# Moving the iota comparison operand of the edge-walk one-hots and relation masks from SBUF into a spare part of a PSUM bank

A Trainium2 kernel in raw Bass, reviewed for correctness before it was run.

## The reference

~~~python
import numpy as np
import jax
import jax.numpy as jnp
def _softmax(x, axis=-1):
    return jax.nn.softmax(x, axis=axis)
def _gelu(x):
    return jax.nn.gelu(x, approximate=True)
def _silu(x):
    return jax.nn.silu(x)
def _sigmoid(x):
    return jax.nn.sigmoid(x)
def _layernorm(x, axis=-1, eps=1e-05):
    m = jnp.mean(x, axis=axis, keepdims=True)
    v = jnp.var(x, axis=axis, keepdims=True)
    return (x - m) / jnp.sqrt(v + eps)
def _scatter_add(tgt, idx, src, axis=0):
    return tgt.at[idx].add(src)
def _segment_sum(src, seg, n):
    return jax.ops.segment_sum(src, seg, n)
kernel_name = 'mk_gnn_preln_d2_gnn_r8_2c0e8a'
def setup_inputs(seed: int=0):
    np.random.seed(seed)
    _w = jnp.asarray
    def _rec_inputs():
        import jax
        import jax.numpy as jnp
        _gk = jax.random.key(seed)
        x = -0.0001126 + 1 * jax.random.normal(jax.random.fold_in(_gk, 1), (3750, 256), jnp.float32)
        _s = jax.random.randint(jax.random.fold_in(_gk, 2), (30000,), 0, 3750, jnp.int32)
        _d = jax.random.randint(jax.random.fold_in(_gk, 3), (30000,), 0, 3750, jnp.int32)
        _loop = jnp.arange(3750, dtype=jnp.int32)
        src = jnp.concatenate([_s, _d, _loop])
        dst = jnp.concatenate([_d, _s, _loop])
        _o = jnp.argsort(dst, stable=True)
        src = src[_o]
        dst = dst[_o]
        edge_type_8 = jax.random.randint(jax.random.fold_in(_gk, 13), (63750,), 0, 8, jnp.int32)
        return (x, src, dst, edge_type_8)
    x, src, dst, edge_type_8 = _rec_inputs()
    def _L0_gnn_setup():
        import jax, jax.numpy as jnp
        import numpy as np
        N_NODES = 3750
        N_EDGES = 60000
        IN_FEAT = 256
        OUT_FEAT = 256
        N_RELS = 8
        N_HEADS = 4
        HEAD_DIM = OUT_FEAT // N_HEADS
        LEAKY_SLOPE = 0.2
        key = jax.random.key(seed)
        ks = jax.random.split(key, 8)
        inputs = jax.random.normal(ks[0], (N_NODES, IN_FEAT), dtype=jnp.float32)
        conv_weights = jax.random.normal(ks[1], (N_RELS, N_HEADS, IN_FEAT, HEAD_DIM), dtype=jnp.float32) * (1.0 / np.sqrt(IN_FEAT))
        attn_l = jax.random.normal(ks[2], (N_RELS, N_HEADS, HEAD_DIM), dtype=jnp.float32) * 0.1
        attn_r = jax.random.normal(ks[3], (N_RELS, N_HEADS, HEAD_DIM), dtype=jnp.float32) * 0.1
        h_bias = jax.random.normal(ks[4], (OUT_FEAT,), dtype=jnp.float32) * 0.02
        edge_src = jax.random.randint(ks[5], (N_EDGES,), 0, N_NODES, dtype=jnp.int32)
        edge_dst = jax.random.randint(ks[6], (N_EDGES,), 0, N_NODES, dtype=jnp.int32)
        edge_type = jax.random.randint(ks[7], (N_EDGES,), 0, N_RELS, dtype=jnp.int32)
        return {'inputs': inputs, 'conv_weights': conv_weights, 'attn_l': attn_l, 'attn_r': attn_r, 'h_bias': h_bias, 'edge_src': edge_src, 'edge_dst': edge_dst, 'edge_type': edge_type}
    _L0_gnn_all = _L0_gnn_setup()
    _L0_gnn_in = {k: v for k, v in _L0_gnn_all.items() if k in ('conv_weights', 'attn_l', 'attn_r', 'h_bias')}
    del _L0_gnn_all
    def _L1_gnn_setup():
        import jax, jax.numpy as jnp
        import numpy as np
        N_NODES = 6250
        N_EDGES = 100000
        IN_CH = 256
        HID_CH = 256
        OUT_CH = 256
        N_LAYERS = 3
        key = jax.random.key(seed)
        ks = jax.random.split(key, 8)
        s_in = 1.0 / np.sqrt(IN_CH)
        s_h = 1.0 / np.sqrt(HID_CH)
        return {'x': jax.random.normal(ks[0], (N_NODES, IN_CH), dtype=jnp.float32), 'W_in': jax.random.normal(ks[1], (IN_CH, HID_CH), dtype=jnp.float32) * s_in, 'b_in': jnp.zeros((HID_CH,), dtype=jnp.float32), 'W_agg': jax.random.normal(ks[2], (N_LAYERS, HID_CH, HID_CH), dtype=jnp.float32) * s_h, 'W_self': jax.random.normal(ks[3], (N_LAYERS, HID_CH, HID_CH), dtype=jnp.float32) * s_h, 'b_hid': jnp.zeros((N_LAYERS, HID_CH), dtype=jnp.float32), 'W_out': jax.random.normal(ks[4], (HID_CH, OUT_CH), dtype=jnp.float32) * s_h, 'b_out': jnp.zeros((OUT_CH,), dtype=jnp.float32), 'edge_index': jax.random.randint(ks[5], (2, N_EDGES), 0, N_NODES, dtype=jnp.int64)}
    _L1_gnn_all = _L1_gnn_setup()
    _L1_gnn_in = {k: v for k, v in _L1_gnn_all.items() if k in ('W_in', 'b_in', 'W_agg', 'W_self', 'b_hid', 'W_out', 'b_out')}
    del _L1_gnn_all
    return {'x': x, 'src': src, 'dst': dst, 'edge_type_8': edge_type_8, 'L0_gnn_conv_weights': _L0_gnn_in['conv_weights'], 'L0_gnn_attn_l': _L0_gnn_in['attn_l'], 'L0_gnn_attn_r': _L0_gnn_in['attn_r'], 'L0_gnn_h_bias': _L0_gnn_in['h_bias'], 'L1_gnn_W_in': _L1_gnn_in['W_in'], 'L1_gnn_b_in': _L1_gnn_in['b_in'], 'L1_gnn_W_agg': _L1_gnn_in['W_agg'], 'L1_gnn_W_self': _L1_gnn_in['W_self'], 'L1_gnn_b_hid': _L1_gnn_in['b_hid'], 'L1_gnn_W_out': _L1_gnn_in['W_out'], 'L1_gnn_b_out': _L1_gnn_in['b_out']}
def reference(x, src, dst, edge_type_8, L0_gnn_conv_weights, L0_gnn_attn_l, L0_gnn_attn_r, L0_gnn_h_bias, L1_gnn_W_in, L1_gnn_b_in, L1_gnn_W_agg, L1_gnn_W_self, L1_gnn_b_hid, L1_gnn_W_out, L1_gnn_b_out):
    import jax
    import jax.numpy as jnp
    def _L0_gnn_ref(inputs, conv_weights, attn_l, attn_r, h_bias, edge_src, edge_dst, edge_type):
        import jax, jax.numpy as jnp
        import numpy as np
        N_NODES = 3750
        N_EDGES = 60000
        IN_FEAT = 256
        OUT_FEAT = 256
        N_RELS = 8
        N_HEADS = 4
        HEAD_DIM = OUT_FEAT // N_HEADS
        LEAKY_SLOPE = 0.2
        feat_all = jnp.einsum('ni,rhid->rnhd', inputs, conv_weights)
        feat_src_e = feat_all[edge_type, edge_src]
        feat_dst_e = feat_all[edge_type, edge_dst]
        el = jnp.sum(feat_src_e * attn_l[edge_type], axis=-1)
        er = jnp.sum(feat_dst_e * attn_r[edge_type], axis=-1)
        e = jax.nn.leaky_relu(el + er, negative_slope=LEAKY_SLOPE)
        m = jax.ops.segment_max(e, edge_dst, num_segments=N_NODES)
        ex = jnp.exp(e - m[edge_dst])
        denom = jax.ops.segment_sum(ex, edge_dst, num_segments=N_NODES)
        alpha = ex / denom[edge_dst]
        h = jax.ops.segment_sum(alpha[..., None] * feat_src_e, edge_dst, num_segments=N_NODES)
        h = h.reshape(N_NODES, OUT_FEAT) + h_bias
        return h
    def _L1_gnn_ref(x, W_in, b_in, W_agg, W_self, b_hid, W_out, b_out, edge_index):
        import jax, jax.numpy as jnp
        import numpy as np
        N_NODES = 6250
        N_EDGES = 100000
        IN_CH = 256
        HID_CH = 256
        OUT_CH = 256
        N_LAYERS = 3
        n = x.shape[0]
        dst = edge_index[0]
        src = edge_index[1]
        n_layers = W_agg.shape[0]
        h = x @ W_in + b_in
        deg = jax.ops.segment_sum(jnp.ones_like(dst, dtype=h.dtype), dst, num_segments=n)
        deg = jnp.maximum(deg, 1.0)[:, None]
        for l in range(n_layers):
            agg = jax.ops.segment_sum(h[src], dst, num_segments=n) / deg
            h = jax.nn.relu(agg @ W_agg[l] + h @ W_self[l] + b_hid[l])
        return h @ W_out + b_out
    edge_index = jnp.stack([src, dst])
    h = jnp.maximum(_layernorm(x, axis=-1), 0.0)
    x = x + _L0_gnn_ref(h, L0_gnn_conv_weights, L0_gnn_attn_l, L0_gnn_attn_r, L0_gnn_h_bias, src, dst, edge_type_8)
    h = jnp.maximum(_layernorm(x, axis=-1), 0.0)
    x = x + _L1_gnn_ref(h, L1_gnn_W_in, L1_gnn_b_in, L1_gnn_W_agg, L1_gnn_W_self, L1_gnn_b_hid, L1_gnn_W_out, L1_gnn_b_out, edge_index)
    return x
_drawn_inputs = setup_inputs
def setup_inputs(seed=0):
    import zlib
    import numpy as np
    out = dict(_drawn_inputs(seed))
    spreads = {'L1_gnn_b_in': (0.0, 0.1), 'L1_gnn_b_hid': (0.0, 0.1), 'L1_gnn_b_out': (0.0, 0.1)}
    factors = {'L0_gnn_h_bias': 3.257}
    for name, (base, spread) in spreads.items():
        noise = np.random.default_rng([zlib.crc32(name.encode()), seed]).standard_normal(out[name].shape)
        drawn = base * np.exp(spread * noise) if base else spread * noise
        out[name] = jnp.asarray(drawn.astype(out[name].dtype))
    for name, factor in factors.items():
        out[name] = (out[name] * factor).astype(out[name].dtype)
    return out
~~~

## The kernel before

This version passed the check below.

Parts that the change does not touch are left out, as marked.

~~~python
import concourse.bass as bass
from concourse import mybir
from collections import namedtuple
from contextlib import ExitStack, nullcontext
FP32 = mybir.dt.float32
BF16 = mybir.dt.bfloat16
F16 = mybir.dt.float16
I16 = mybir.dt.int16
I32 = mybir.dt.int32
ALU = mybir.AluOpType
ACT = mybir.ActivationFunctionType
AX = mybir.AxisListType
P = 128
N, E, F, R, H, D = 3750, 63750, 256, 8, 4, 64
LAYERS = 3
K2 = F // P
NBLK = (N + P - 1) // P
NC = 8
CW = 4 * P
NP = NC * CW
NTAB = (NBLK + 1) * P
RH = R * H
U, G = 12, 3
QT = 4
NQT = U // QT
UH = U * H
TB = U * G
ADDED = U
TURNS = -(-E // (P * TB))
TURNS_SORTED = -(-(E + ADDED * N) // (P * TB))
SUBS = TURNS * G
CT, CR = 7, 4
T = CT * P
NS = T // U
PADSRC = NBLK * P
FE = F + H
RW = FE
BIG = 1e30
EPS = 1e-5
SLOPE = 0.2
WK, CQ = 16, 512
NQ = P // WK
NREAL = -(-N // WK)
NTW = NBLK * P // WK
BLOCK_W = [NREAL * (b + 1) // NBLK - NREAL * b // NBLK for b in range(NBLK)]
ROWS = NTW * WK
TILES, TILES_SORTED = -(-E // P), -(-(E + ADDED * N) // (4 * P)) * 4
DEPTH = 3
RING = 8
GRAIN = 32
BBS = (4, 5, 6, 7)
KEPT_W = 4
EARLY = 10
OUTS = (0, 1, 7)
ERB, CHB = 2, 3
CHUNK_END = (6, 11, 17, 23, 28, 34, 40, SUBS - 1)
RM = H * (2 * U + U + 1)
MW = 3 * P
KB = 5
WLEN = 9604
Build = namedtuple("Build", "free pair evicted")
class Chain:
    def __init__(self, eng, sem, before=0):
        self.eng, self.sem, self.before, self.n = eng, sem, before, 0
    def link(self, ins):
        ins.then_inc(self.sem, 1)
        self.n += 1
        self.eng.wait_ge(self.sem, self.before + self.n)
def gnn_kernel(nc, x, src, dst, etype, conv_w, attn_l, attn_r, h_bias, w_in, b_in, w_agg, w_self,
               b_hid, w_out, b_out, out):
    ctx = ExitStack()
    with ctx:
        gat = ExitStack()
        def kept(name, shape, dt=FP32):
            return ctx.enter_context(nc.sbuf_tensor(name, shape, dt))
        def sb(name, shape, dt=FP32):
            return gat.enter_context(nc.sbuf_tensor(name, shape, dt))
        def dram(name, shape, dt=FP32):
            return nc.dram_tensor(name, shape, dt, kind="Internal").ap()
        names = {}
        phase_sems = []
        def sem(name):
            names[name] = names.get(name, 0) + 1
            s = nc.alloc_semaphore(f"{name}_{names[name]}")
            phase_sems.append(s)
            return s
        passed = nc.alloc_semaphore("passed")
        s_ga = [nc.alloc_semaphore(f"rows_gathered{g}") for g in range(G * NQT)]
        def end_phase():
# ... lines 90 to 94 left out
            for s in phase_sems:
                nc.release_semaphore(s)
# ... lines 97 to 113 left out
        PS = ctx.enter_context(nc.psum_tensor("PS", [P, 8, 512], FP32))
# ... lines 115 to 169 left out
        built = Build(*[nc.alloc_semaphore(a) for a in ("pair_free", "pair_ready", "window_evicted")])
        s_rel = nc.alloc_semaphore("codes_shifted")
        s_cl = [nc.alloc_semaphore(f"pairs_loaded{i}") for i in range(4)]
        FIRST_W = [sum(BLOCK_W[0:b]) for b in range(NBLK + 1)]
        pairs_in = work[:, 8192:8192 + NREAL * DEPTH * 2].rearrange("p (w t a) -> p w t a", w=NREAL, t=DEPTH)
        s_stored = [nc.alloc_semaphore(f"window_stored{i}") for i in range(KEPT_W)]
        def shift_codes(dve, b):
            first, many = FIRST_W[b], BLOCK_W[b]
            dve.wait_ge(s_cl[b % 4], loaded(b))
            dve.wait_ge(built.pair, first * DEPTH + 1)
            dve.tensor_tensor(rel[:, 0:many, :], pairs_in[:, first:first + many, :, 0],
                              win_f[:, first:first + many].unsqueeze(2).to_broadcast([P, many, DEPTH]), ALU.subtract
                              ).then_inc(s_rel, 1)
            dve.wait_ge(s_rel, b + 1)
        def window_dve(dve, w, k):
            dve.wait_ge(built.free, w * DEPTH + DEPTH)
            for j in range(DEPTH):
                s = (w * DEPTH + j) % RING
                dve.tensor_scalar(code[:, s, :], iota_c[:, 0:P], rel[:, k, j:j + 1], None, ALU.is_equal)
                dve.tensor_scalar(other[:, s, :], iota_c[:, :], pairs_in[:, w, j, 1:2], None, ALU.is_equal
                                  ).then_inc(built.pair, 1)
        def window_pe(pe, w):
            wait_past(pe, built.evicted, w + 1 - len(BBS))
            for j in range(DEPTH):
                s = (w * DEPTH + j) % RING
                pe.wait_ge(built.pair, w * DEPTH + (j + 2))
                pe.matmul(PS[:, BBS[w % len(BBS)], :], code[:, s, :], other[:, s, :], start=(j == 0), stop=(j == DEPTH - 1)
                          ).then_inc(built.free, 1)
        def window_act(act, w):
            act.wait_ge(built.free, w * DEPTH + (DEPTH + RING))
            wait_past(act, s_stored[w % KEPT_W], w // KEPT_W * 16)
            act.activation(counts[:, w % KEPT_W, :], PS[:, BBS[w % len(BBS)], :], ACT.Copy).then_inc(built.evicted, 1)
        def window_sp(sp, w):
            sp.wait_ge(built.evicted, w + 1)
            sp.dma_start(a_tab[w * P:(w + 1) * P, :], counts[:, w % KEPT_W, :]).then_inc(s_stored[w % KEPT_W], 16)
        def when(eng, flag):
# ... lines 206 to 222 left out
        s_ld, s_xl, s_at = [nc.alloc_semaphore(a) for a in ("vectors_loaded", "all_x_loaded", "weights_in")]
# ... lines 224 to 352 left out
        SW = -(-(E + ADDED * N) // (4 * P)) * 4
        EXTRA = P * SW - E
        head_rows, head_cols = divmod(EXTRA, SW)
        rec_tab = dram("rec_tab", [P * SW, 4])
        def sort_edges(flag, key_array, other_array):
# ... lines 358 to 370 left out
            s_sc = [nc.alloc_semaphore(f"scattered{i}_{flag}") for i in range(4)]
            STEPS = 8
# ... lines 373 to 589 left out
        PARTS_T = P // GRAIN
# ... lines 591 to 600 left out
        DUP = 14
        with nc.Block() as block:
# ... lines 603 to 698 left out
            def _(sp):
# ... lines 700 to 704 left out
                for buf, v in ((hb_b, h_bias), (bout_b, b_out)):
                    sp.dma_start(buf[:, :], v.rearrange("(o n) -> o n", o=1).to_broadcast([P, F])).then_inc(s_ld, 16)
                sp.dma_start(bin_c[:, :], b_in.rearrange("(k p) -> p k", p=P),
                             allow_slow_non_contiguous=True).then_inc(s_ld, 16)
# ... lines 709 to 712 left out
                for a, n in ((csx, U + 1), (cbx, U), (cnx, U)):
                    for h in range(H):
                        sp.dma_start(rm_tab[:, at:at + n].unsqueeze(0), a).then_inc(s_rw, 16)
                        at += n
                sp.wait_ge(s_rw, 16 * 3 * H)
# ... lines 718 to 738 left out
        with nc.Block() as block:
            @block.vector
            def _(dve):
# ... lines 742 to 748 left out
                def step(c, slot, first, last):
                    if not last:
                        ln_stats(dve, x_rows(c + 1), c + 1, 1 - slot, s_bs, s_vr)
                    if not first:
                        wait_past(dve, s_tp, c - 1)
                    ln_finish(dve, x_rows(c), c, slot, s_sd, s_rs, s_hn, hN[:, slot, :, :])
                    if not isinstance(c, int) or c > 1:
                        keep(c - 2, slot)
# ... lines 757 to 835 left out
        ring = work[:, 0:TB * RW].rearrange("p (s f) -> p s f", s=TB)
        onehot = stg[:, 0:U * P].rearrange("p (s n) -> p s n", s=U)
        onehotT = stg[:, U * P:2 * U * P]
        dst_b = stg[:, 3072:3072 + U * P // 2].bitcast(I16)
        x_first, mid, h0, hn_b = [stg[:, 3840 + 1024 * i:4864 + 1024 * i] for i in range(4)]
        xb = [x_first, side[:, 3584:4608]]
        hin = stg[:, 7936:7936 + 4 * RW].rearrange("p (b f) -> p b f", b=4)
        fout = stg[:, 7936:7936 + 2 * 2 * FE].rearrange("p (s r f) -> p s r f", s=2, r=2)
        b4 = lambda a: a.rearrange("p (b f) -> p b f", b=4)
        k2 = lambda a: a.rearrange("p (k n) -> p k n", k=K2)
        x1_rows = x1_tab.rearrange("(c b p) f -> c p b f", b=4, p=P)
        y_rows = y_tab.rearrange("(c b p) f -> c p b f", b=4, p=P)
        h_rows = h_tab.rearrange("(c b p) f -> c p b f", b=4, p=P)
        BOUND = PS[:, 5:7, :]
        LAST = N - (NC - 1) * CW - P
        hn = b4(hn_b)
        outs = sb("outs", [P, G, RW])
        dcol = sb("dcol", [P, G])
        er_win = sb("er_win", [P, RH])
        er_sel = sb("er_sel", [P, G, UH])
        tmask = sb("tmask", [P, U, R])
        tsel = sb("tsel", [P, U, R, H])
        sc = sb("sc", [P, UH])
        mk = sb("mk", [UH, MW])
        fw, bw, top, shifted = [sb(a, [UH, P]) for a in ("fw", "bw", "top", "shifted")]
        cd = sb("cd", [UH, 2])
        rm = sb("rm", [1, RM])
        cs_row, cb_row, cn_row = (rm[:, 0:H * (U + 1)], rm[:, H * (U + 1):H * (2 * U + 1)], rm[:, H * (2 * U + 1):RM])
        a_row, p_row = [sb(a, [1, H * (U + 1)]) for a in ("a_row", "p_row")]
        q_row, c_row, d_row = [sb(a, [1, UH]) for a in ("q_row", "c_row", "d_row")]
        fac_x, fac = sb("fac_x", [1, 2 * H]), sb("fac", [1, 2 * H])
        carried = sb("carried", [1, RW])
        pad_row = sb("pad_row", [1, FE])
        rden = sb("rden", [P, 4, H])
        V_PS, A_PS, F_PS = PS[0:UH, CHB, 0:P], PS[0:1, CHB, 128:128 + UH], PS[0:1, CHB, 176:176 + UH]
        CD_PS, BACK_PS, ROW_PS = PS[0:UH, CHB, 224:226], PS[:, CHB, 0:UH], PS[0:1, CHB, 226:226 + FE]
        by_head = lambda a: a.rearrange("p (h t) -> p h t", h=H)
        EXT = FE
        (s_fm, s_fe, s_hz, s_in, s_pr) = [nc.alloc_semaphore(a) for a in (
            "feat_summed", "feat_kept", "h_zeroed", "step_buffers_set", "pad_row_stored")]
        s_fs = [nc.alloc_semaphore(f"feat_stored{i}") for i in range(2)]
        (s_ix, s_gat, s_sa, s_sd, s_oh, s_db, s_ew, s_oT, s_er, s_sel, s_mk, s_c1, s_v, s_c2, s_r, s_c3, s_cd, s_c4,
         s_bk, s_ex, s_fx, s_rs, s_grp, s_ev, s_hs, s_kc, s_kp, s_dc) = [sem(a) for a in (
             "idx_ready", "quarter_summed", "quarters_scaled", "first_quarter_scaled", "onehots_ready", "dst_loaded",
             "er_window_loaded", "onehotT_ready", "er_ready", "er_selected", "masks_loaded", "scores_ready",
             "scores_turned", "rows_scanned", "ends_rowed", "carries_ready", "carries_turned", "shifted_ready",
             "shifted_turned", "weights_ready", "carry_factor_ready", "carried_ready", "group_summed", "group_kept",
             "group_stored", "chain_links", "select_links", "row_chosen")]
        (s_w, s_hl, s_sx, s_x1, s_xb, s_bs, s_vr, s_sd2, s_rs2, s_hn, s_t2, s_ht, s_wi, s_h0, s_t3, s_tb, s_st) = [sem(a) for a in (
             "weights_loaded", "h_loaded", "x1_stored", "x1_steps", "x1_biased", "stats_done", "var_ready",
             "std_done", "rstd_done", "hn_ready", "hn_turned", "ht_ready", "input_layer_summed", "h0_kept",
             "rows_summed", "rows_ready", "rows_stored")]
        def settle(eng, i):
            if not isinstance(i, int):
                eng.sem_inc(passed, 1)
        def num(i, j, per, plus):
            return i * (G * per) + (j * per + plus)
        def after(i, j, d):
            return i + (j + d) // G, (j + d) % G
        def ahead(i, j):
            return after(i, j, 3 if isinstance(i, int) else 2)
        def inside(i, j):
            return not isinstance(i, int) or i * G + j < SUBS
        X1_STEPS = 5
        s_xl = [sem(f"x_loaded{i}") for i in range(2)]
        def chunk(eng, c, turn):
            past, upto = [eng.value_load(cuts_i[0:1, c + j:c + j + 1], min_val=0, max_val=TURNS_SORTED) for j in range(2)]
            with eng.If(upto - past > 0):
                with eng.Fori(past, upto) as i:
                    turn(i)
            return upto
        def at(s):
            return s // G, s % G
        def walk(eng, step, part, begin):
            with when(eng, 3):
                begin(False)
                for s in range(SUBS):
                    step(s // G, s % G, last=(s == SUBS - 1))
# ... lines 914 to 926 left out
        with nc.Block() as block:
            @block.gpsimd
            def _(pool):
# ... lines 930 to 936 left out
                with when(pool, 3):
                    for s in range(SUBS):
                        i, j = at(s)
                        for q in range(NQT):
                            if s >= G:
                                pool.wait_ge(s_gat, num(i, j, NQT, q + 1 - (G - 1) * NQT))
                            for u in range(q * QT, (q + 1) * QT):
                                gather(j * U + u, s_ga[j * NQT + q], fidx_i[:, s * U + u:s * U + u + 1])
                with when(pool, 2):
                    n = turns_of(pool)
                    def gathers(i, j):
                        for q in range(NQT):
                            pool.wait_ge(s_ix, num(i, j, NQT, q + 1))
                            settle(pool, i)
                            for u in range(j * U + q * QT, j * U + (q + 1) * QT):
                                gather(u, s_ga[j * NQT + q], idx_ring[:, u:u + 1])
                    with pool.Fori(0, n) as i:
# ... lines 954 to 957 left out
            def _(act):
# ... lines 959 to 977 left out
                def weigh(i, j):
                    tiles = ring[:, j * U:(j + 1) * U, F:FE]
                    act.wait_ge(s_bk, num(i, j, 1, 1))
                    act.activation(tiles, by_head(BACK_PS).rearrange("p h t -> p t h"), ACT.Exp).then_inc(s_ex, 1)
                    act.activation(fac[:, 0:H], fac_x[:, 0:H], ACT.Exp).then_inc(s_fx, 1)
                def scale(i, j, q, half):
                    for u in range(half * QT // 2, (half + 1) * QT // 2):
                        s = j * U + q * QT + u
                        for h in range(H):
                            a = ring[:, s, h * D:(h + 1) * D]
# ... lines 988 to 990 left out
                def index(i, j, q):
                    act.wait_ge(s_gat, num(i, j, NQT, q + 1 + NQT))
                    act.sem_inc(passed, 1)
                    t = (j * NQT + q) * QT
                    act.copy(idx_ring[:, t:t + QT], fidx_i[:, bass.ds(num(i, j, U, G * U + q * QT), QT)]).then_inc(s_ix, 1)
                def keep(i, j):
                    act.wait_ge(s_grp, num(i, j, 1, 2))
                    act.wait_ge(s_hs, num(i, j, 16, 16))
                    act.activation(outs[:, j, 0:EXT], PS[:, OUTS[j], 0:EXT], ACT.Copy).then_inc(s_ev, 1)
                def step(i, j, last=False):
                    nxt = after(i, j, 1)
# ... lines 1002 to 1006 left out
                    if not last:
                        act.wait_ge(s_rs, num(i, j, 2, 2))
                        weigh(*nxt)
                    keep(i, j)
                    if not last:
                        act.wait_ge(s_ex, num(*nxt, 1, 2))
                        for half in range(2):
                            scale(*nxt, 1, half)
# ... lines 1015 to 1039 left out
                def begin(dynamic):
                    if dynamic:
                        for q in range(G * NQT):
                            act.copy(idx_ring[:, q * QT:(q + 1) * QT], fidx_i[:, q * QT:(q + 1) * QT]).then_inc(s_ix, 1)
                    weigh(0, 0)
                    act.wait_ge(s_ex, 2)
                    for half in range(2):
                        scale(0, 0, 1, half)
                walk(act, step, part, begin)
            @block.tensor
            def _(pe):
# ... lines 1051 to 1064 left out
                def er_of(i, j):
# ... lines 1066 to 1069 left out
                    for u in range(U):
                        mm = pe.matmul(PS[:, ERB, u * RH:(u + 1) * RH], onehotT[:, u * P:(u + 1) * P], er_win[:, :],
                                       start=True, stop=True)
                    mm.then_inc(s_er, 1)
                def turn_scores(i, j):
                    pe.wait_ge(s_c1, num(i, j, 1, 1))
                    pe.wait_ge(s_ex, num(i, j, 1, 1))
                    settle(pe, i)
                    pe.transpose(V_PS, sc[:, :], ident[:, :]).then_inc(s_v, 1)
# ... lines 1079 to 1088 left out
                def turn_back(i, j):
                    pe.wait_ge(s_c4, num(i, j, 1, 1))
                    settle(pe, i)
                    pe.transpose(BACK_PS, shifted[:, :], ident[0:UH, 0:UH]).then_inc(s_bk, 1)
                def old_row(i, j):
                    pe.wait_ge(s_ev, num(i, j, 1, 3))
                    if isinstance(i, int):
                        chosen = dsel[:, i * G + j:i * G + j + 1]
                    else:
                        pe.wait_ge(s_dc, num(i, j, 1, 1))
                        settle(pe, i)
                        chosen = dcol[:, j:j + 1]
                    pe.matmul(ROW_PS, chosen, outs[:, (j - 1) % G, 0:EXT],
                              start=True, stop=True).then_inc(s_cd, 1)
                def quarter_sum(i, j, q):
# ... lines 1104 to 1108 left out
                    if q == 0:
                        pe.wait_ge(s_ev, num(i, j, 1, 1))
                        settle(pe, i)
                    for u in range(QT):
                        t = q * QT + u
                        mm = pe.matmul(PS[:, OUTS[j], 0:EXT], onehot[:, t, :], ring[:, j * U + t, 0:EXT],
                                       start=(t == 0), stop=(t == U - 1), skip_group_check=True)
                    mm.then_inc(s_gat, 1)
                def step(i, j, last=False):
# ... lines 1118 to 1127 left out
                    quarter_sum(i, j, 2)
                    pe.wait_ge(s_rs, num(i, j, 2, 2))
                    settle(pe, i)
                    pe.matmul(PS[0:1, OUTS[j], 0:EXT], ones[0:1, 0:1], carried[:, 0:EXT], start=False, stop=True,
                              skip_group_check=True).then_inc(s_grp, 1)
                    if not last:
                        turn_back(*nxt)
# ... lines 1135 to 1165 left out
                    turn_carries(0, 0).then_inc(s_cd, 1)
                    turn_back(0, 0)
                    if not dynamic:
                        er_of(0, 2)
                pe.wait_ge(s_fe, 2 * 4 * NBLK)
                pe.wait_ge(built.evicted, NREAL)
                walk(pe, step, part, begin)
            @block.vector
            def _(dve):
                dve.memset(outs[:, :, :], 0.0).then_inc(s_in, 1)
                dve.memset(pad_row[:, 0:F], 0.0).then_inc(s_in, 1)
                dve.memset(pad_row[:, F:FE], -BIG).then_inc(s_in, 1)
                dve.memset(a_row[:, :], -BIG).then_inc(s_in, 1)
                dve.memset(d_row[:, :], -BIG).then_inc(s_in, 1)
                dve.memset(fac[:, :], 1.0).then_inc(s_in, 1)
                dve.wait_ge(s_in, 6)
                dve.sem_inc(built.free, RING)
                dve.sem_inc(built.pair, 1)
                dve.sem_inc(s_gat, NQT)
                for s in (s_er, s_sel, s_ex, s_grp):
                    dve.sem_inc(s, 1)
                dve.sem_inc(s_ev, G)
                dve.sem_inc(s_in, 1)
                w = 0
                for b in range(NBLK):
                    many = BLOCK_W[b]
                    shift_codes(dve, b)
                    for k in range(many):
                        window_dve(dve, w + k, k)
                    w += many
                tiles_of = lambda i, j, q, n: bass.ds(num(i, j, U, q * QT), n)
                def make_turned(i, j):
                    dve.wait_ge(s_db, num(i, j, 16, 16))
                    dve.wait_ge(s_er, num(i, j, 1, 1))
                    dve.tensor_scalar(onehotT, dst_b, nodeid[:, bass.ds(num(i, j, 1, 0), 1)], None, ALU.is_equal
                                      ).then_inc(s_oT, 1)
                def select(i, j):
                    c = Chain(dve, s_kp, num(i, j, 2, 0))
                    c.link(dve.tensor_tensor(
                        tmask[:, :, :], typ_t[:, tiles_of(i, j, 0, U)].unsqueeze(2).to_broadcast([P, U, R]),
                        iota_w[:, 0:R].unsqueeze(1).to_broadcast([P, U, R]), ALU.is_equal))
                    dve.wait_ge(s_er, num(i, j, 1, 2))
                    c.link(dve.tensor_tensor(tsel[:, :, :, :].rearrange("p u r h -> p (u r) h"),
                                             PS[:, ERB, 0:U * RH].rearrange("p (n h) -> p n h", h=H),
                                             tmask[:, :, :].rearrange("p u r -> p (u r)").unsqueeze(2)
                                             .to_broadcast([P, U * R, H]), ALU.mult))
                    dve.tensor_reduce(by_head(er_sel[:, j, :]).rearrange("p h t -> p t h"),
                                      tsel[:, :, :, :].rearrange("p u r h -> p u h r"), AX.X, ALU.add).then_inc(s_sel, 1)
                CHAIN = 12
                def score(i, j):
                    for q in range(NQT):
                        dve.wait_ge(s_ga[j * NQT + q], i * (16 * QT) + 16 * QT)
                    dve.wait_ge(s_sel, num(i, j, 1, 2))
                    er = by_head(er_sel[:, j, :]).rearrange("p h t -> p t h")
                    c = Chain(dve, s_kc, num(i, j, CHAIN, 0))
                    c.link(dve.tensor_tensor(by_head(sc[:, :]).rearrange("p h t -> p t h"),
                                             ring[:, j * U:(j + 1) * U, F:FE], er, ALU.add))
                    dve.scalar_tensor_tensor(sc[:, :], sc[:, :], SLOPE, sc[:, :], ALU.mult, ALU.max).then_inc(s_c1, 1)
                def scan(i, j):
                    dve.wait_ge(s_v, num(i, j, 1, 1))
                    dve.wait_ge(s_mk, num(i, j, 80, 80))
                    dve.tensor_tensor_scan(fw[:, :], mk[:, 0:P], V_PS, -BIG, ALU.add, ALU.max).then_inc(s_c2, 1)
                    dve.tensor_tensor_scan(bw[:, ::-1], mk[:, 1:P + 1][:, ::-1], V_PS[:, ::-1], -BIG, ALU.add, ALU.max
                                           ).then_inc(s_c2, 1)
                    dve.wait_ge(s_c2, num(i, j, 2, 2))
                    c = Chain(dve, s_kc, num(i, j, CHAIN, 1))
                    c.link(dve.tensor_tensor(top[:, :], fw[:, :], bw[:, :], ALU.max))
                def carry(i, j, first=False):
                    heads = lambda a: a[:, :].rearrange("p (h t) -> p h t", h=H)
                    dve.wait_ge(s_r, num(i, j, 1, 1))
                    if not first:
                        dve.wait_ge(s_fx, num(i, j, 1, 0))
                    c = Chain(dve, s_kc, num(i, j, CHAIN, 2))
                    c.link(dve.tensor_copy(heads(a_row)[:, :, 1:U + 1], by_head(A_PS)))
                    c.link(dve.tensor_tensor_scan(p_row[:, :], cs_row, a_row[:, :], -BIG, ALU.add, ALU.max))
                    c.link(dve.tensor_tensor_scan(q_row[:, ::-1], cb_row[:, ::-1], F_PS[:, ::-1], -BIG, ALU.add, ALU.max))
                    c.link(dve.tensor_tensor(heads(c_row), heads(p_row)[:, :, 0:U], by_head(cn_row), ALU.add))
                    dve.tensor_tensor(heads(d_row)[:, :, 0:U - 1], heads(q_row)[:, :, 1:U], by_head(cn_row)[:, :, 1:U],
                                      ALU.add).then_inc(s_c3, 1)
                    c.link(dve.tensor_tensor(fac_x[:, H:2 * H], heads(q_row)[:, :, 0], heads(c_row)[:, :, 0], ALU.max))
                    c.link(dve.tensor_tensor(fac_x[:, 0:H], heads(c_row)[:, :, 0], fac_x[:, H:2 * H], ALU.subtract))
                    c.link(dve.tensor_copy(heads(a_row)[:, :, 0], heads(p_row)[:, :, U]))
                def bring(i, j):
                    dve.wait_ge(s_fx, num(i, j, 1, 1))
                    dve.wait_ge(s_grp, num(i, j, 1, 1))
                    dve.tensor_tensor(carried[:, 0:F].rearrange("p (h d) -> p h d", h=H),
                                      ROW_PS[:, 0:F].rearrange("p (h d) -> p h d", h=H),
                                      fac[:, 0:H].unsqueeze(2).to_broadcast([1, H, D]), ALU.mult).then_inc(s_rs, 1)
                    dve.tensor_tensor(carried[:, F:EXT], ROW_PS[:, F:EXT], fac[:, 0:H], ALU.mult).then_inc(s_rs, 1)
                def shift(i, j, now=None):
                    dve.wait_ge(s_cd, num(i, j, 1, 1))
                    if now:
                        bring(*now)
                    c = Chain(dve, s_kc, num(i, j, CHAIN, 9))
                    c.link(dve.tensor_copy(cd[:, :], CD_PS))
                    c.link(dve.scalar_tensor_tensor(top[:, :], mk[:, P:2 * P], cd[:, 0:1], top[:, :], ALU.add, ALU.max))
                    c.link(dve.scalar_tensor_tensor(top[:, :], mk[:, 2 * P:MW], cd[:, 1:2], top[:, :], ALU.add, ALU.max))
                    dve.tensor_tensor(shifted[:, :], V_PS, top[:, :], ALU.subtract).then_inc(s_c4, 1)
                def onehots(i, j, q):
                    dve.wait_ge(s_gat, num(i, j, NQT, q + 1))
                    dve.tensor_tensor(
                        onehot[:, q * QT:(q + 1) * QT, :], iota_w[:, :].unsqueeze(1).to_broadcast([P, QT, P]),
                        dstloc[:, tiles_of(i, j, q, QT)].unsqueeze(2).to_broadcast([P, QT, P]), ALU.is_equal
                    ).then_inc(s_oh, 1)
                def scale(i, j):
                    dve.wait_ge(s_ex, num(i, j, 1, 2))
                    tiles = slice(j * U, j * U + QT)
                    rows = ring[:, tiles, 0:F].rearrange("p u (h d) -> p u h d", h=H)
                    dve.tensor_tensor(rows, rows, ring[:, tiles, F:FE].unsqueeze(3).to_broadcast([P, QT, H, D]), ALU.mult
                                      ).then_inc(s_sd, 1)
                def step(i, j, last=False):
                    nxt, then, far = after(i, j, 1), after(i, j, 2), ahead(i, j)
                    if not isinstance(i, int):
                        dve.tensor_copy(dcol[:, j:j + 1], dsel[:, bass.ds(num(i, j, 1, 0), 1)]).then_inc(s_dc, 1)
                    if not last:
                        score(*nxt)
                    onehots(i, j, NQT - 1)
                    if not last:
                        scan(*nxt)
                    if isinstance(i, int) and inside(*then):
                        select(*then)
                    if inside(*far):
                        make_turned(*far)
                    if not last:
                        carry(*nxt)
                        onehots(*nxt, 0)
                        shift(*nxt, now=(i, j))
                        onehots(*nxt, 1)
                    else:
                        dve.wait_ge(s_cd, num(*nxt, 1, 1))
                        bring(i, j)
                    if not last:
# ... lines 1298 to 1300 left out
                def part(c):
# ... lines 1302 to 1309 left out
                    heads = hin[:, :, 0:F].rearrange("p b (h d) -> p b h d", h=H)
                    k.link(dve.tensor_tensor(heads, heads, rden[:, :, 0:H].unsqueeze(3).to_broadcast([P, 4, H, D]), ALU.mult))
                    k.link(dve.tensor_tensor(b4(xc), b4(xc), hb_b[:, :].unsqueeze(1).to_broadcast([P, 4, F]), ALU.add))
                    k.link(dve.tensor_tensor(b4(xc), b4(xc), hin[:, :, 0:F], ALU.add))
                    rows = lambda b: b4(xc)[:, b, :]
# ... lines 1315 to 1317 left out
                    dve.wait_ge(s_hn, 4 * c + 4)
                    dve.tensor_tensor(b4(xc), b4(xc), bout_b[:, :].unsqueeze(1).to_broadcast([P, 4, F]), ALU.add
                                      ).then_inc(s_xb, 1)
                def begin(dynamic):
# ... lines 1322 to 1335 left out
            def _(sp):
# ... lines 1337 to 1347 left out
                for b in range(NBLK):
# ... lines 1349 to 1353 left out
                    if b < NC * 3 and b % 3 == 1:
                        at_row = b // 3 * CW
                        sp.dma_start(h_tab[at_row:at_row + CW, :].rearrange("(b p) f -> p b f", p=P),
                                     outs[:, 0:1, :].to_broadcast([P, 4, RW])).then_inc(s_hz, 16)
                    if b in (24, 26):
                        load_x((b - 24) // 2)
                    if b == 28:
                        sp.dma_start(a_tab[NREAL * P:NTW * P, :].rearrange("(w p) c -> p w c", p=P),
                                     outs[:, 0:1, 0:CQ // 2].bitcast(F16).to_broadcast([P, NTW - NREAL, CQ])
                                     ).then_inc(s_hz, 16)
                sp.wait_ge(s_hz, 16 * (NC + 1))
                sp.sem_inc(s_hs, 16 * G)
                sp.sem_inc(s_tb, 1)
                sp.sem_inc(s_st, 16)
# ... lines 1368 to 1371 left out
                def load_dst(i, j):
                    wait_past(sp, s_oT, num(i, j, 1, 0))
                    settle(sp, i)
                    sp.dma_start(dst_b, dst_tab.rearrange("(o c) p j -> o (c p j)", o=1)[
                        :, bass.ds(num(i, j, U * P, 0), U * P)].to_broadcast([P, U * P])).then_inc(s_db, 16)
                def load_er(i, j):
                    sp.wait_ge(s_er, num(i, j, 1, 1))
# ... lines 1379 to 1387 left out
                def store_group(i, j):
                    sp.wait_ge(s_ev, num(i, j, 1, 4))
                    settle(sp, i)
                    sp.wait_ge(s_hs, num(i, j, 16, 16 * G))
                    settle(sp, i)
                    sp.dma_start(h_tab[bass.ds(base_of(i, j), P), :], outs[:, j, :]).then_inc(s_hs, 16)
                def load_h(c, stores):
                    sp.wait_ge(s_hs, stores)
                    settle(sp, stores)
                    wait_past(sp, s_x1, X1_STEPS * c)
# ... lines 1398 to 1468 left out
                for k in range(KEPT_W):
                    sp.wait_ge(s_stored[k], 16 * ((NREAL + KEPT_W - 1 - k) // KEPT_W))
        end_phase()
        again = Build(*[sem(a) for a in ("pair_free", "pair_ready", "window_evicted")])
        s_rt, s_as, s_rs = sem("rest_taken"), sem("counts_stored"), sem("rest_stored")
        REAL = NTW
# ... lines 1475 to 1482 left out
        with nc.Block() as block:
            @block.vector
            def _(dve):
                with when(dve, 1):
# ... lines 1487 to 1489 left out
                    with dve.Fori(0, REAL) as w:
                        first, upto = pairs_of(dve, w)
                        lo = dve.value_load(lo_i[0:1, bass.ds(w, 1)], min_val=0, max_val=T - 1)
                        with dve.Fori(first, upto) as p:
# ... lines 1494 to 1497 left out
                            dve.tensor_scalar(ring_slot(other, p), iota_c[:, :], col_t[:, bass.ds(t, 1)], None,
                                              ALU.is_equal).then_inc(again.pair, 1)
                        dve.wait_ge(again.evicted, w + 2)
                        dve.wait_ge(s_rs, w * 16 + 16)
                        dve.tensor_tensor(counts[:, 1, :], PS[:, BBS[0], :], counts[:, 0, :], ALU.subtract
                                          ).then_inc(s_rt, 1)
            @block.tensor
            def _(pe):
                with when(pe, 1):
                    with pe.Fori(0, REAL) as w:
# ... lines 1508 to 1513 left out
                        with pe.If(upto - first - 1 > 0):
                            with pe.Fori(first + 1, upto) as p:
                                pair(p, False)
                        pe.wait_ge(again.evicted, w + 2)
                        pe.wait_ge(s_rt, w + 2)
                        pe.sem_inc(passed, 1)
            @block.scalar
            def _(act):
                with when(act, 1):
                    with act.Fori(0, REAL) as w:
                        upto = pairs_of(act, w)[1]
                        act.wait_ge(again.free, upto + RING)
                        act.wait_ge(s_as, w * 16 + 16)
                        act.activation(counts[:, 0, :], PS[:, BBS[0], :], ACT.Copy).then_inc(again.evicted, 1)
            @block.sync
            def _(sp):
                with when(sp, 1):
                    sp.sem_inc(s_as, 16)
                    sp.sem_inc(s_rs, 16)
                    with sp.Fori(0, REAL) as w:
                        sp.wait_ge(again.evicted, w + 2)
                        sp.dma_start(a_tab[bass.ds(w * P, P), :], counts[:, 0, :]).then_inc(s_as, 16)
                        sp.wait_ge(s_rt, w + 2)
                        sp.dma_start(res_tab[bass.ds(w * P, P), :], counts[:, 1, :]).then_inc(s_rs, 16)
                    sp.wait_ge(s_as, REAL * 16 + 16)
                    sp.wait_ge(s_rs, REAL * 16 + 16)
        end_phase()
        gat.close()
        NU = LAYERS * NQ
        cols_of = [min(CQ, N - u * CQ) for u in range(NQ)]
        blocks_of = [-(-n // P) for n in cols_of]
        PARTS = NBLK // KB
        SLOTS = 3
# ... lines 1547 to 1551 left out
        TAIL = N - (NBLK - 1) * P
# ... lines 1553 to 1555 left out
        SUMS = lambda ug, n: PS[:, 2 * (ug % 3):2 * (ug % 3) + 2, 0:n]
        DEGREES = lambda ug, n: PS[:, 2 * ((ug + 2) % 3), 0:n]
# ... lines 1558 to 1570 left out
        with nc.Block() as block:
# ... lines 1572 to 1720 left out
            def _(dve):
# ... lines 1722 to 1752 left out
                for ug in range(NU):
# ... lines 1754 to 1764 left out
                    dve.tensor_tensor(mean[:, :, 0:n], SUMS(ug, n),
                                      rdeg[:, u, 0:n].unsqueeze(1).to_broadcast([P, K2, n]), ALU.mult).then_inc(s_mean, 1)
                    dve.wait_ge(s_mean, ug + 1)
                    dve.wait_ge(s_self, ug + 1)
# ... lines 1769 to 1784 left out
_INS = ["x", "src", "dst", "edge_type_8", "L0_gnn_conv_weights", "L0_gnn_attn_l", "L0_gnn_attn_r",
        "L0_gnn_h_bias", "L1_gnn_W_in", "L1_gnn_b_in", "L1_gnn_W_agg", "L1_gnn_W_self", "L1_gnn_b_hid",
        "L1_gnn_W_out", "L1_gnn_b_out"]
def kernel(**inputs):
# ... lines 1789 to 1794 left out
    for name in _INS:
        a = _np.ascontiguousarray(inputs[name])
        arrays[f"in_{name}"] = a
        args.append(nc.dram_tensor(f"in_{name}", a.shape, _mybir.dt.from_np(a.dtype), kind="ExternalInput").ap())
    args.append(nc.dram_tensor("out_0", (N, F), _mybir.dt.float32, kind="ExternalOutput").ap())
# ... lines 1800 to 1803 left out
~~~

## The change

During the edge walk, the Vector engine builds `onehot` and `tmask` by comparing an iota against per-edge columns, and both operands come from SBUF. The change copies `iota_w` once into the last 128 columns of bank `ERB`, which the relation scores leave free, and uses that copy as the iota operand. Each comparison then has only one SBUF input, so it should no longer compete with GpSimd for the shared SBUF read interface while GpSimd issues gathers. A new semaphore, `psum_constants_set`, orders the copy before its first use.

~~~diff
--- before.py
+++ after.py
@@ -866,22 +866,24 @@
         fac_x, fac = sb("fac_x", [1, 2 * H]), sb("fac", [1, 2 * H])
         carried = sb("carried", [1, RW])
         pad_row = sb("pad_row", [1, FE])
         rden = sb("rden", [P, 4, H])
+        IOTA_PS = PS[:, ERB, 384:384 + P]
         V_PS, A_PS, F_PS = PS[0:UH, CHB, 0:P], PS[0:1, CHB, 128:128 + UH], PS[0:1, CHB, 176:176 + UH]
         CD_PS, BACK_PS, ROW_PS = PS[0:UH, CHB, 224:226], PS[:, CHB, 0:UH], PS[0:1, CHB, 226:226 + FE]
         by_head = lambda a: a.rearrange("p (h t) -> p h t", h=H)
         EXT = FE
         (s_fm, s_fe, s_hz, s_in, s_pr) = [nc.alloc_semaphore(a) for a in (
             "feat_summed", "feat_kept", "h_zeroed", "step_buffers_set", "pad_row_stored")]
         s_fs = [nc.alloc_semaphore(f"feat_stored{i}") for i in range(2)]
         (s_ix, s_gat, s_sa, s_sd, s_oh, s_db, s_ew, s_oT, s_er, s_sel, s_mk, s_c1, s_v, s_c2, s_r, s_c3, s_cd, s_c4,
-         s_bk, s_ex, s_fx, s_rs, s_grp, s_ev, s_hs, s_kc, s_kp, s_dc) = [sem(a) for a in (
+         s_bk, s_ex, s_fx, s_rs, s_grp, s_ev, s_hs, s_kc, s_kp, s_dc, s_ip) = [sem(a) for a in (
              "idx_ready", "quarter_summed", "quarters_scaled", "first_quarter_scaled", "onehots_ready", "dst_loaded",
              "er_window_loaded", "onehotT_ready", "er_ready", "er_selected", "masks_loaded", "scores_ready",
              "scores_turned", "rows_scanned", "ends_rowed", "carries_ready", "carries_turned", "shifted_ready",
              "shifted_turned", "weights_ready", "carry_factor_ready", "carried_ready", "group_summed", "group_kept",
-             "group_stored", "chain_links", "select_links", "row_chosen")]
+             "group_stored", "chain_links", "select_links", "row_chosen",
+             "psum_constants_set")]
         (s_w, s_hl, s_sx, s_x1, s_xb, s_bs, s_vr, s_sd2, s_rs2, s_hn, s_t2, s_ht, s_wi, s_h0, s_t3, s_tb, s_st) = [sem(a) for a in (
              "weights_loaded", "h_loaded", "x1_stored", "x1_steps", "x1_biased", "stats_done", "var_ready",
              "std_done", "rstd_done", "hn_ready", "hn_turned", "ht_ready", "input_layer_summed", "h0_kept",
              "rows_summed", "rows_ready", "rows_stored")]
@@ -1192,8 +1194,11 @@
                     shift_codes(dve, b)
                     for k in range(many):
                         window_dve(dve, w + k, k)
                     w += many
+                dve.wait_ge(built.evicted, NREAL)
+                dve.tensor_copy(IOTA_PS, iota_w[:, :]).then_inc(s_ip, 1)
+                dve.wait_ge(s_ip, 1)
                 tiles_of = lambda i, j, q, n: bass.ds(num(i, j, U, q * QT), n)
                 def make_turned(i, j):
                     dve.wait_ge(s_db, num(i, j, 16, 16))
                     dve.wait_ge(s_er, num(i, j, 1, 1))
@@ -1202,9 +1207,9 @@
                 def select(i, j):
                     c = Chain(dve, s_kp, num(i, j, 2, 0))
                     c.link(dve.tensor_tensor(
                         tmask[:, :, :], typ_t[:, tiles_of(i, j, 0, U)].unsqueeze(2).to_broadcast([P, U, R]),
-                        iota_w[:, 0:R].unsqueeze(1).to_broadcast([P, U, R]), ALU.is_equal))
+                        IOTA_PS[:, 0:R].unsqueeze(1).to_broadcast([P, U, R]), ALU.is_equal))
                     dve.wait_ge(s_er, num(i, j, 1, 2))
                     c.link(dve.tensor_tensor(tsel[:, :, :, :].rearrange("p u r h -> p (u r) h"),
                                              PS[:, ERB, 0:U * RH].rearrange("p (n h) -> p n h", h=H),
                                              tmask[:, :, :].rearrange("p u r -> p (u r)").unsqueeze(2)
@@ -1263,9 +1268,9 @@
                     dve.tensor_tensor(shifted[:, :], V_PS, top[:, :], ALU.subtract).then_inc(s_c4, 1)
                 def onehots(i, j, q):
                     dve.wait_ge(s_gat, num(i, j, NQT, q + 1))
                     dve.tensor_tensor(
-                        onehot[:, q * QT:(q + 1) * QT, :], iota_w[:, :].unsqueeze(1).to_broadcast([P, QT, P]),
+                        onehot[:, q * QT:(q + 1) * QT, :], IOTA_PS.unsqueeze(1).to_broadcast([P, QT, P]),
                         dstloc[:, tiles_of(i, j, q, QT)].unsqueeze(2).to_broadcast([P, QT, P]), ALU.is_equal
                     ).then_inc(s_oh, 1)
                 def scale(i, j):
                     dve.wait_ge(s_ex, num(i, j, 1, 2))
~~~

## The check

The check is the build for the chip, then a run in the instruction-level simulator with its race detector on. The run must end, and the outputs must be finite and agree with the reference within bounds. The ways it can end:

A. it passes
B. a data race: two accesses to the same memory (SBUF, PSUM or DRAM) that nothing orders, a PSUM bank conflict among them
C. a semaphore race: a wait that different increments can meet, or an increment or clear that is not ordered with a wait and can change what the wait sees
D. deadlock or hang: instructions wait on each other for ever, whether the build finds the cycle, the simulator stops, or the run times out
E. NaN or inf turns up in an output or on the way
F. wrong values: finite, but they differ from the reference by more than the check allows
G. a read of memory that was never written or still holds another tile's data, or an access out of bounds
H. the build refuses the kernel: no space, an operand or instruction that the hardware rules do not allow, or a check of the builder such as low-precision accumulation
I. the chip stops the program with an error

## The review, before the run

**Layout.** `RH` = 8·4 = 32 and `U` = 12, so `er_of` writes columns 0..383 of bank 2. `IOTA_PS = PS[:, ERB, 384:384 + P]` takes columns 384..511. The bytes are disjoint and end exactly at the 512-column bank limit.

**Written bits.** Each `er_of` matmul has `start=True`, which clears written bits across the whole bank but not data. The iota survives, and no matmul accumulates onto it.

**Operands.** The copy writes fp32 to PSUM, which is legal. `onehots` and the mask in `select` each have one PSUM and one SBUF input, never two from PSUM. Integers 0..127 are exact, so values and shapes are unchanged.

**New semaphore.** `s_ip` gets one increment and one wait for 1, outside any loop. No cycle is added: `built.evicted` reaches `NREAL` without anything later on the Vector engine.

**First writes.** The copy waits for `built.evicted >= NREAL`, but not for `s_fe`, which the Tensor engine also waits for. If the feature pass uses bank 2, safety rests on ScalarE's program order in omitted lines. The first `er_of` must follow `make_turned`, which follows the copy, so that side is ordered.

**Bank sharing during the walk (least trust).** Before the change, bank `ERB` had one writer, `er_of` on the Tensor engine, and one reader, the `tsel` product in `select`. `s_er` and `s_sel` made them take turns. The iota now makes every `onehots` call and the first instruction of `select` read the same bank. The Trainium skill's PSUM page says that two engines on one bank and quadrant collide even at disjoint columns. Disjoint bytes are therefore no protection; the accesses need a semaphore between them.

Trace static step s on the Vector engine:
- `select` of s+2.
- `make_turned` of s+3, which increments `s_oT`.
- `carry` of s+1.
- `onehots(s+1, 0)`.
- `shift` of s+1, whose last instruction increments `s_c4`.
- `onehots(s+1, 1)`.
- In the next step, `score`, then `onehots(s+1, 2)`.

The scores for s+3 must be produced after `s_oT` of s+3 and before `select` of s+3 passes `s_er`. All three `onehots` calls for s+1 lie inside that interval.

On the Tensor engine, the visible prologue runs `turn_back(0, 0)` and then `er_of(0, 2)`. The matching place in step s is after `turn_back(*nxt)`, giving `er_of` of s+3; those lines are omitted. `turn_back` waits for `s_c4`, so it starts as `onehots(s+1, 1)` starts. Twelve matmuls into bank 2 follow while the Vector engine streams 4·128 = 512 elements per partition out of bank 2.

The waits do not separate them:
- `onehots` waits only for `s_gat >= 3·step + q + 1`. The count starts at `NQT` = 3, so this means the previous step's same quarter has been summed. It says nothing about `er_of`.
- What `er_of` needs of the Vector engine (the turned one-hot, the previous selection) comes from instructions before these `onehots`. `s_oh` is waited for only in `quarter_sum`, and the `quarter_sum` calls that use these one-hots come later.
- `onehots(s+1, 2)` needs `quarter_sum(s, 2)`, which precedes `turn_back` and hence `er_of`. It is equally unordered.

The mask in `select` is exposed too: its iota read stands before `dve.wait_ge(s_er, num(i, j, 1, 2))`, the wait that proves the matmuls finished. Most likely: Only an `er_of` placed before the row-end transposes that feed `s_r` would close this, and the prologue argues against that.

The pattern repeats for nearly all 51 static steps, so the race detector should report a Tensor write against a Vector read of bank 2. Values in the simulator would probably be right, since no bytes overlap. A repair would order each iota read against `er_of`, or put the iota in a bank the Tensor engine does not write during the walk.

Chances: A 8%, B 84%, C 1%, D 1%, E 1%, F 2%, G 1%, H 2%, I 0%.

Forecast: B.

## The result

The version failed with a data race.

~~~text
PsumBankConflict: PSUM bank conflict (core 0): PE WRITE(PS) and the earlier DVE READ(PS) both use PSUM bank 2, partitions 0-31, and nothing orders them: the earlier instruction is DVE instruction #1674 and engine PE is only synchronized with DVE instructions through #1673. Two engines may not access one 2048-byte PSUM bank within the same 32-partition quadrant at the same time, reads included and whether or not their bytes overlap (here partitions 0-127 on DVE and 0-127 on PE): the bank is one single-ported RAM per partition and the hardware does not arbitrate. On trn2 the NEFF runs to completion and NRT reports TRAINIUM_NC_ERROR_TYPE_PSUM_COLLISION (NRT_EXEC_COMPLETED_WITH_ERR, code 1004), a colliding read can return corrupted data and a colliding Activation or DVE write is mostly dropped; measured for every pairing of a PE write, an Activation read or write and a DVE read or write in one block, clean across quadrants and across banks. Order the two with a semaphore wait, or put them on different banks. (neuron-cc's scheduler fences such pairs, in a pass concourse does not run; Tile serializes the accesses to each PSUM bank.)
Prior Instruction I-18444 : DVE TensorTensor out=[dt.float32@tmask_set:[[96, 128], [1, 96]]] in=[dt.float16@typ_t_set:[[896, 128], [1, 12], [0, 8]], dt.float32@PS_set+1408:[[4096, 128], [0, 12], [1, 8]]] op=AluOpType.is_equal  update:S[select_links_1]++1
Current Instruction I-11950 :  PE Matmult wait:S[er_selected_1]>=1 out=[dt.float32@PS_set+1024:[[4096, 128], [1, 32]]] in=[dt.float32@er_win_set:[[32, 128], [1, 32]], dt.float32@stg_set+1536:[[9216, 128], [1, 128]]] start_tensor_calc=True stop_tensor_calc=True tile_size=(128, 128) tile_position=(0, 0) 
~~~

## The repair

A later version passed the same check. Against the failing version:

~~~diff
--- before.py
+++ after.py
@@ -861,19 +861,19 @@
         cd = sb("cd", [UH, 2])
         rm = sb("rm", [1, RM])
         cs_row, cb_row, cn_row = (rm[:, 0:H * (U + 1)], rm[:, H * (U + 1):H * (2 * U + 1)], rm[:, H * (2 * U + 1):RM])
         a_row, p_row = [sb(a, [1, H * (U + 1)]) for a in ("a_row", "p_row")]
         q_row, c_row, d_row = [sb(a, [1, UH]) for a in ("q_row", "c_row", "d_row")]
         fac_x, fac = sb("fac_x", [1, 2 * H]), sb("fac", [1, 2 * H])
         carried = sb("carried", [1, RW])
         pad_row = sb("pad_row", [1, FE])
         rden = sb("rden", [P, 4, H])
-        IOTA_PS = PS[:, ERB, 384:384 + P]
+        IOTA_PS = PS[:, 4, 0:P]
         V_PS, A_PS, F_PS = PS[0:UH, CHB, 0:P], PS[0:1, CHB, 128:128 + UH], PS[0:1, CHB, 176:176 + UH]
         CD_PS, BACK_PS, ROW_PS = PS[0:UH, CHB, 224:226], PS[:, CHB, 0:UH], PS[0:1, CHB, 226:226 + FE]
         by_head = lambda a: a.rearrange("p (h t) -> p h t", h=H)
         EXT = FE
         (s_fm, s_fe, s_hz, s_in, s_pr) = [nc.alloc_semaphore(a) for a in (
             "feat_summed", "feat_kept", "h_zeroed", "step_buffers_set", "pad_row_stored")]
         s_fs = [nc.alloc_semaphore(f"feat_stored{i}") for i in range(2)]
         (s_ix, s_gat, s_sa, s_sd, s_oh, s_db, s_ew, s_oT, s_er, s_sel, s_mk, s_c1, s_v, s_c2, s_r, s_c3, s_cd, s_c4,
          s_bk, s_ex, s_fx, s_rs, s_grp, s_ev, s_hs, s_kc, s_kp, s_dc, s_ip) = [sem(a) for a in (
@@ -1202,19 +1202,19 @@
                 def make_turned(i, j):
                     dve.wait_ge(s_db, num(i, j, 16, 16))
                     dve.wait_ge(s_er, num(i, j, 1, 1))
                     dve.tensor_scalar(onehotT, dst_b, nodeid[:, bass.ds(num(i, j, 1, 0), 1)], None, ALU.is_equal
                                       ).then_inc(s_oT, 1)
                 def select(i, j):
                     c = Chain(dve, s_kp, num(i, j, 2, 0))
                     c.link(dve.tensor_tensor(
                         tmask[:, :, :], typ_t[:, tiles_of(i, j, 0, U)].unsqueeze(2).to_broadcast([P, U, R]),
-                        IOTA_PS[:, 0:R].unsqueeze(1).to_broadcast([P, U, R]), ALU.is_equal))
+                        iota_w[:, 0:R].unsqueeze(1).to_broadcast([P, U, R]), ALU.is_equal))
                     dve.wait_ge(s_er, num(i, j, 1, 2))
                     c.link(dve.tensor_tensor(tsel[:, :, :, :].rearrange("p u r h -> p (u r) h"),
                                              PS[:, ERB, 0:U * RH].rearrange("p (n h) -> p n h", h=H),
                                              tmask[:, :, :].rearrange("p u r -> p (u r)").unsqueeze(2)
                                              .to_broadcast([P, U * R, H]), ALU.mult))
                     dve.tensor_reduce(by_head(er_sel[:, j, :]).rearrange("p h t -> p t h"),
                                       tsel[:, :, :, :].rearrange("p u r h -> p u h r"), AX.X, ALU.add).then_inc(s_sel, 1)
                 CHAIN = 12
                 def score(i, j):
~~~

## Which parts matter

Each of these was run through the same check:

- only the part of the repair at lines 870 to 870 (from `IOTA_PS = PS[:, ERB, 384:384 + P]`) of the failing version: passed the check
- only the part of the repair at lines 1211 to 1211 (from `IOTA_PS[:, 0:R].unsqueeze(1).to_broadcast([P, U, R]), ALU.is_equal))`) of the failing version: failed with a data race, as before

## Why

**The fault.** `IOTA_PS = PS[:, ERB, 384:384 + P]` puts a constant that the Vector engine reads all through the walk into bank 2. The Tensor engine writes that bank at every `er_of`. The bytes are disjoint: `er_of` fills columns 0 to 383 and the iota lies in 384 to 511. The rule the checker applies is per bank and quadrant, so disjoint bytes do not help.

**The message, decoded.**
- A bank holds 512 fp32 columns. `PS_set+1408` is 2·512 + 384, the start of the iota in bank 2.
- `PS_set+1024` is 2·512, bank 2 from column 0. The write is 32 columns wide, which is one `RH`. Its other operand, `stg_set+1536`, starts at `U * P` = 1536, the start of `onehotT`. This is the `u` = 0 matmul of an `er_of`.
- The earlier instruction writes `tmask`, so it is the first link in `select`. Its `typ_t` operand has no offset. `tiles_of` gives `num(i, j, U, 0)`, which is zero only at i = 0, j = 0. This is the mask of `select(0, 0)`.
- The matmul waits for `er_selected_1` >= 1. The prologue seeds `s_sel` with 1, so this wait needs no `select` to have run.

**Why nothing orders them.** In `select(0, 0)` the mask comes first and `dve.wait_ge(s_er, num(i, j, 1, 2))` after it. `s_er` is seeded with 1, so that wait, for 2, is the first proof in `select` that the first `er_of` is done. The mask has already read the bank. In the other direction, the tool says that the Tensor engine is synchronized only through Vector instruction #1673, one short of the mask, #1674.

Before the change the mask read `iota_w` in SBUF. The only visible `select` access to bank 2 was the `tsel` product, which stands behind the `s_er` wait and ahead of `s_sel`.

**The repair.** It has two parts, and the runs separate them.
- `IOTA_PS = PS[:, 4, 0:P]` alone passes. The reads of the iota and the `er_of` writes then use different banks, which removes the conflict itself; it does not hide it from the check. Bank 4 belongs to `BBS`, but the copy stands behind `dve.wait_ge(built.evicted, NREAL)`, so the windows are finished with it. The visible walk uses banks 0, 1, 2, 3 and 7.
- Returning the mask to `iota_w` alone fails with a data race as before. It removes the reported pair, but `onehots` still reads the iota in bank 2. This part is neither sufficient nor needed for the check. The runs do not show why the final version keeps it.

The line of the copy, the semaphore `s_ip` and its wait stay as they were, though the copy now writes bank 4; the reported pair does not involve them.

**Not settled.** The message of the second part run is not printed. The remaining repeated reads of bank 2's iota are in `onehots`, so these are the likely party, but the pair is not shown. The place of `er_of` inside the Tensor engine's `step` is left out, as is the Vector engine's `begin`. It is not shown what #1673 is, nor whether the pair comes from the static or the dynamic walk's prologue. Moving the `s_er` wait ahead of the mask would order the reported pair, but the second part run suggests that it would not be enough (not run).

## On a chip

Yes, it can do harm: the Trainium skill's PSUM page and the tool message both say that the hardware does not arbitrate such a pair, that the run ends with status 1004 and that a colliding read can return wrong data, which here would corrupt a relation mask or a one-hot. The detector reports a missing order; whether the two accesses would meet in time in this kernel on a chip is not shown.

## The review in hindsight

The review named the bank, both engines and the letter. The deciding step was refusing to accept disjoint columns as protection ("Disjoint bytes are therefore no protection") and then asking which wait lies between each iota read and `er_of`.

Two points are weaker. Its argument for `onehots`, which it put first, leans on a guessed place for `er_of` in omitted lines, and it treated the mask as second. The pair reported was the mask, and most of that one is in visible lines: the read stands before the `s_er` wait, and the seed of 1 lets the first `er_of` pass its wait on `s_sel`; the order inside the Vector engine's `begin` is not shown. Its remark that "Only an `er_of` placed before the row-end transposes that feed `s_r` would close this" considers the steady state of the static walk, where the `s_v` wait in `scan` already orders the mask behind `er_of`, and not the first trip. Still, the failed part run suggests that the mask was not the only exposed read.

The count "51 static steps" is wrong. `TURNS` is ⌈63750 / (128·36)⌉ = 14, so `SUBS` is 42. Nothing in the forecast depended on it.

## What to carry to other kernels

When an operand moves into spare columns of a PSUM bank, treat every access to it, the write that fills it included, as an access to the whole bank, and list every other engine that uses that bank on the same quadrants. For each such pair, find the wait that separates them, starting with the first trip, where seeded semaphores can let the first use through. Reverting the one reported read may leave other unordered reads in the same bank; here, moving the constant to another bank was the part that passed alone.
